# A change to a kernel

A Trainium2 kernel in raw Bass for eight cores. Each change is traced through the code before it is run; then its result is given, and at the end why.

## The inputs

The reference program's inputs, by name, type and shape, before any split over the cores:

~~~text
x: float32 [64, 64, 64, 32]
L0_conv_w1r: float32 [32, 32, 16, 16, 16]
L0_conv_w1i: float32 [32, 32, 16, 16, 16]
L0_conv_w2r: float32 [32, 32, 16, 16, 16]
L0_conv_w2i: float32 [32, 32, 16, 16, 16]
L0_conv_w3r: float32 [32, 32, 16, 16, 16]
L0_conv_w3i: float32 [32, 32, 16, 16, 16]
L0_conv_w4r: float32 [32, 32, 16, 16, 16]
L0_conv_w4i: float32 [32, 32, 16, 16, 16]
L1_conv_grid: float32 [12]
L1_conv_W: float32 [32, 8]
L2_conv_W: float32 [4, 3, 3, 32, 32]
L2_conv_b: float32 [4, 32]
L3_conv_W: float32 [32, 32, 32, 32]
~~~

## The kernel

This version passes the check below. Parts that the changes do not touch are left out, as marked.

~~~python
from contextlib import ExitStack
import concourse.bass as bass
from concourse import mybir
F32 = mybir.dt.float32
BF16 = mybir.dt.bfloat16
ALU = mybir.AluOpType
ACT = mybir.ActivationFunctionType
AX_X = mybir.AxisListType.X
D = H = W = 64
C = 32
G = 16
PAIR = 2
NP = D // PAIR
CORES = 8
OWN = D // CORES
OP = OWN // PAIR
PARTS = 2
PART_PAIRS = OP // PARTS
M = 16
KH = 2 * M
KHP = M + 1
KW = M
M3 = 32
KNOTS, BASES, ORDER = 12, 8, 3
# ... lines 25 to 35 left out
    def sb(self, name, shape, dt=F32):
        return self.ctx.enter_context(self.nc.sbuf_tensor(f"{self.tag}_{name}", shape, dt, side=self.side))
    def ps(self, name, cols=512):
        return self.ctx.enter_context(self.nc.psum_tensor(f"{self.tag}_{name}", [128, cols], F32))
    def sem(self, name):
        return self.ctx.enter_context(self.nc.semaphore(f"{self.tag}_{name}"))
# ... lines 42 to 102 left out
def row_variance_tensor(pe, st, i):
    pe.wait_ge(st.s_sq, i + 1)
    for d2 in range(PAIR):
        ins = pe.matmul(st.pv[:, d2 * 32:d2 * 32 + 32], st.var[:, d2, :],
# ... lines 107 to 113 left out
        self.bn = [pl.sb(f"bn{p}", [128, G, 6]) for p in range(2)]
        self.sums = pl.sb("sums", [128, 2, G])
        self.avg_in = pl.sem("avg_in")
        self.minus_mean = [pl.sb(f"minus_mean{p}", [128, G]) for p in range(2)]
        self.dev = pl.sb("dev", [128, G, 2])
        self.dev2 = pl.sb("dev2", [128, G, 2])
        self.sq2 = pl.sb("sq2", [128, G, 2])
        self.ve = pl.sb("ve", [128, 2, G])
        self.turned = [pl.sb(f"turned{p}", [128, PAIR * G]) for p in range(2)]
        self.root = [pl.sb(f"root{p}", [128, PAIR]) for p in range(4)]
        self.rstd = pl.sb("rstd", [128, PAIR, 2 * G])
        self.mhalf = pl.sb("mhalf", [128, PAIR])
        self.avg = pl.sb("avg", [128, 128])
        self.pmv = pl.ps("pmv")[:, 0:2 * G]
        self.s_bn, self.s_ms, self.s_pmv = pl.sem("s_bn"), pl.sem("s_ms"), pl.sem("s_pmv")
        self.s_mean, self.s_dev, self.s_dev2 = pl.sem("s_mean"), pl.sem("s_dev"), pl.sem("s_dev2")
        self.s_sq2, self.s_sq = pl.sem("s_sq2"), pl.sem("s_sq")
        self.s_ve, self.s_turn, self.s_root = pl.sem("s_ve"), pl.sem("s_turn"), pl.sem("s_root")
        self.s_rstd, self.s_mh = pl.sem("s_rstd"), pl.sem("s_mh")
class Layer0:
    QUARTER = NP // 4
# ... lines 135 to 146 stand in the diff
        self.w_in = [pl.sem(f"w_in{p}") for p in range(self.FIRST)]
        self.fd, self.ed = pl.sb("fd", [128, 128]), pl.sb("ed", [128, 2, 128])
        self.diag = pl.sb("diag", [128, 8])
        self.tables_in = pl.sem("tables_in")
        self.z_out = [pl.sem(f"z_out{p}") for p in range(self.ZBUFS)]
        self.read = 0
    def read_back(self, eng, spectra_dram, lo, hi, cut=0, cuts=1):
        for p in range(self.ZBUFS):
            eng.wait_ge(self.z_out[p], 64 * ((hi + self.ZBUFS - 1 - p) // self.ZBUFS))
        quarter, width = lo // self.QUARTER, KW * 1024 // cuts
# ... lines 157 to 174 stand in the diff
        turn, slot = divmod(half - self.FIRST, self.RING)
        return slot, (half - self.FIRST if turn == 0 else half - self.RING), turn + 2
    def weights_of(self, half):
        slot = self.place(half)[0]
        return self.once[slot - self.RING] if slot >= self.RING else self.w_buf[slot]
    def load_weights(self, eng, half):
        eng.dma_start(self.weights_of(half)[:, :], self.weights[half]).then_inc(self.w_in[self.place(half)[0]], 16)
    def load_piece(self, eng, half, piece):
        eng.dma_start(self.weights_of(half)[piece::self.PIECES], self.weights[half][piece::self.PIECES]
                      ).then_inc(self.w_in[self.place(half)[0]], 16)
    def loaded(self, half):
        slot, _, times = self.place(half)
        return self.w_in[slot], 16 * (self.PIECES + times - 1)
def phase_forward(nc, x, consts, spectra_dram, l0):
    with ExitStack() as ctx:
        pl = Places(nc, ctx, "A")
        BUFS = 5
        last, (once, turned) = l0.w_buf[l0.EARLY], l0.once
        X = [once[:, 0:ROW], once[:, ROW:2 * ROW], last[:, 0:ROW], last[:, ROW:2 * ROW], pl.sb("x4", [128, ROW])[:]]
# ... lines 194 to 200 stand in the diff
        P_z = [[pl.ps(f"pz{p}{half}") for half in range(2)] for p in range(2)]
        st = ForwardStats(pl)
        s_const = pl.sem("const")
        x_in = [pl.sem(f"x_in{p}") for p in range(BUFS)]
        z_out = l0.z_out
        s_xn = {"act": pl.sem("xn_act"), "pool": pl.sem("xn_pool")}
        s_h, s_rows, s_w, s_z = pl.sem("h"), pl.sem("rows"), pl.sem("w"), pl.sem("z")
        xv = x.rearrange("(n d) h w c -> n h d (w c)", d=PAIR)
        block = ctx.enter_context(nc.Block())
        STEPS = NP + 3
        BANKS = [(0, 6), (6, 11), (11, 16)]
        ON_ACT = 8
        PIECE_AT = {2 + 7 * i // 4: divmod(i, l0.PIECES) for i in range(l0.EARLY * l0.PIECES)}
        READ_AT = {hi + 4 + cut: (hi - l0.QUARTER, hi, cut) for hi in (8, 16, 24) for cut in range(4)}
        def store(eng, n, signs):
            p, (quarter, at) = n % ZBUFS, divmod(n, l0.QUARTER)
            eng.wait_ge(s_z, 2 * (n + 1))
# ... lines 218 to 227 stand in the diff
                sp.dma_start(X[s % BUFS], xv[s]).then_inc(x_in[s % BUFS], 16)
            load(0)
            sp.dma_start(st.avg[:], consts["avg"]).then_inc(st.avg_in, 16)
            load(1)
            for dst, name in ((fh, "fh0"), (fw, "fw0")):
                sp.dma_start(dst[:], consts[name]).then_inc(s_const, 16)
            load(2)
            for s in range(STEPS):
                if s + 3 < NP:
                    if s + 3 >= BUFS:
                        for e in s_xn.values():
                            sp.wait_ge(e, s + 3 - BUFS + 1)
                    load(s + 3)
                if s == 4:
                    for dst, name in ((l0.fd, "fd0"), (l0.ed, "ed0"), (l0.diag, "diag8")):
                        sp.dma_start(dst[:], consts[name]).then_inc(l0.tables_in, 16)
                if NP - 2 <= s <= NP:
                    for e in s_xn.values():
# ... lines 246 to 273 stand in the diff
                lo, hi = BANKS[b]
                act.wait_ge(s_h, len(BANKS) * n + b + 1)
                if b == 0 and n >= 2:
                    act.wait_ge(s_w, n - 1)
                act.activation(rows[n % 2][:, lo:hi].rearrange("p g r n -> p (g r n)"),
                               P_h[b][:, 0:(hi - lo) * 2 * PAIR * KHP], ACT.Copy).then_inc(s_rows, 1)
            for s in range(NP + 1):
                if s >= 1:
                    keep_rows(s - 1, 0)
                if s < NP:
                    act.wait_ge(st.s_mean, s + 1)
                    if s >= 2:
                        act.wait_ge(s_h, len(BANKS) * (s - 1))
                    for g in range(ON_ACT):
                        ins = act.activation(XN[s % 2][:, g * 128:g * 128 + 128].rearrange("p (c w) -> p c w", c=2),
                                             X[s % BUFS].rearrange("p (w g c) -> p g c w", g=G, c=2)[:, g],
                                             ACT.Identity, bias=st.minus_mean[s % 2][:, g:g + 1])
                    ins.then_inc(s_xn["act"], 1)
# ... lines 292 to 298 stand in the diff
                pool.wait_ge(st.s_turn, n + 1)
                if n >= 4:
                    pool.wait_ge(st.s_rstd, PAIR * (n - 3))
                pool.tensor_tensor(st.root[n % 4][:], st.turned[n % 2][:, 0:PAIR], st.mhalf[:], ALU.pow).then_inc(st.s_root, 1)
            pool.memset(st.mhalf[:], -0.5).then_inc(st.s_mh, 1)
            pool.wait_ge(st.s_mh, 1)
            for n in range(NP):
                pool.wait_ge(st.s_mean, n + 1)
                if n >= 2:
                    pool.wait_ge(s_h, len(BANKS) * (n - 1))
                pool.tensor_tensor(XN[n % 2][:, ON_ACT * 128:].rearrange("p (g c w) -> p g c w", c=2, w=W),
                                   X[n % BUFS].rearrange("p (w g c) -> p g c w", g=G, c=2)[:, ON_ACT:],
                                   st.minus_mean[n % 2][:, ON_ACT:].unsqueeze(2).unsqueeze(3)
                                   .broadcast_to([128, G - ON_ACT, 2, W]), ALU.add).then_inc(s_xn["pool"], 1)
                if n >= 1:
                    root(n - 1)
            root(NP - 1)
        @block.vector
        def _(dve):
            def spectra(m):
                p = m % ZBUFS
                dve.wait_ge(st.s_root, m + 1)
                if m >= 1:
                    dve.wait_ge(s_z, 2 * m)
                for d2 in range(PAIR):
                    dve.transpose(st.rstd[:, d2], st.root[m % 4][:, d2:d2 + 1].broadcast_to([128, 2 * G])
# ... lines 325 to 334 stand in the diff
            for s in range(STEPS):
                k, m = s - 1, s - 3
                if s < NP:
                    dve.wait_ge(x_in[s % BUFS], 16 * (s // BUFS + 1))
                    xg = X[s % BUFS].rearrange("p (w g c) -> p g w c", g=G, c=2)
                    for g in range(G):
                        ins = dve.bn_stats(st.bn[s % 2][:, g, :], xg[:, g])
                    ins.then_inc(st.s_bn, 1)
                    dve.wait_ge(st.s_bn, s + 1)
                    dve.tensor_tensor(st.sums[:, 0], st.bn[s % 2][:, :, 1], st.bn[s % 2][:, :, 4], ALU.add).then_inc(st.s_ms, 1)
                if m >= 0:
                    spectra(m)
                if s <= NP:
                    dve.wait_ge(st.s_pmv, s + 1)
                if s < NP:
                    dve.tensor_tensor(st.dev[:, :, :], st.bn[s % 2][:, :, 1::3], st.pmv[:, 0:G].unsqueeze(2).broadcast_to([128, G, 2]),
                                      ALU.subtract).then_inc(st.s_dev, 1)
                if 0 <= k < NP:
                    if k >= 1:
                        dve.wait_ge(st.s_turn, k)
                    dve.tensor_scalar(st.ve[:], st.pmv[:, G:2 * G].unsqueeze(1).broadcast_to([128, 2, G]), 1.0 / W, EPS,
                                      ALU.mult, ALU.add).then_inc(st.s_ve, 1)
                if s < NP:
# ... lines 358 to 360 left out
                if 0 <= k < NP:
# ... lines 362 to 365 left out
                if s < NP:
                    dve.wait_ge(st.s_dev2, s + 1)
                    dve.tensor_tensor(st.sq2[:, :, :], st.dev2[:, :, :], st.bn[s % 2][:, :, 2::3], ALU.add).then_inc(st.s_sq2, 1)
                    if s >= 2:
                        for e in s_xn.values():
# ... lines 371 to 375 left out
        def _(pe):
            pe.wait_ge(st.avg_in, 16)
            def averages(s):
                lo, hi = (0 if s < NP else G), (2 * G if s >= 1 else G)
                if s < NP:
# ... lines 381 to 387 left out
                pe.matmul(st.pmv[:, lo:hi], st.avg[:, :], st.sums[:].rearrange("p a g -> p (a g)")[:, lo:hi],
                          start=True, stop=True).then_inc(st.s_pmv, 1)
            def over_h(n, b):
                if b == 0:
                    pe.wait_ge(s_xn["act"], n + 1)
                    pe.wait_ge(s_xn["pool"], n + 1)
                if n >= 1:
                    pe.wait_ge(s_rows, len(BANKS) * (n - 1) + b + 1)
                lo, hi = BANKS[b]
                width = 2 * PAIR * KHP
                for g in range(lo, hi):
                    ins = pe.matmul(P_h[b][:, (g - lo) * width:(g - lo + 1) * width], XN[n % 2][:, g * 128:g * 128 + 128],
                                    fh[:, :], start=True, stop=True)
                ins.then_inc(s_h, 1)
            def over_w(n):
                pe.wait_ge(s_rows, len(BANKS) * (n + 1))
                if n >= 2:
                    pe.wait_ge(s_z, 2 * (n - 1))
                for half in range(2):
                    for ri in range(2):
                        ins = pe.matmul(P_z[n % 2][half][:, 0:8 * PAIR * KHP], fw[:, ri, :],
                                        rows[n % 2][:, half * 8:half * 8 + 8, ri], start=(ri == 0), stop=(ri == 1))
                ins.then_inc(s_w, 1)
            for s in range(NP + 2):
                if s <= NP:
                    averages(s)
                if s == 1:
                    pe.wait_ge(s_const, 32)
                if 1 <= s <= NP:
                    over_h(s - 1, 0)
                if s >= 2:
                    over_w(s - 2)
# ... lines 420 to 430 stand in the diff
        R = [pl.sb(f"r{p}", [128, 4, 2, C]) for p in range(2)]
        Y = [(pl, Places(nc, ctx, "B", side="right"))[p].sb(f"y{p}", [128, 2, 4, 4, C]) for p in range(2)]
        P_d = pl.ps("pd", 2 * 512)
        P_m = [pl.ps(f"pm{p}", 2 * 512) for p in range(2)]
        P_y = [pl.ps(f"py{p}") for p in range(2)]
        s_zero = [pl.sem(f"zero{p}") for p in range(2)]
        s_turned, s_f, s_mm, s_cross = pl.sem("turned"), pl.sem("f"), pl.sem("mm"), pl.sem("cross")
        s_r, s_b, s_y = pl.sem("r"), pl.sem("b"), pl.sem("y")
# ... lines 439 to 445 stand in the diff
            eng.wait_ge(s_y, 8 * g + 8)
            for kg in groups:
                eng.dma_start(dst[g, kg], Y[g % 2][kg * 32:kg * 32 + 2 * OWN].rearrange("p h k w o -> p h k (w o)")
                              ).then_inc(y_out[g % 2], 16)
        def operands(eng, copy, share, kw):
            eng.wait_ge(s_f, kw + 1)
            if kw < 2:
                eng.wait_ge(s_zero[kw], 1)
            else:
                eng.wait_ge(s_mm, 4 * (kw - 1))
            for k4 in (share, 2 + share):
                for rq in range(4):
                    role, q = divmod(rq, 2)
                    to = (2 * q + role) * 32
                    copy(SZ[kw % 2][to:to + 32, k4, :, :, q, :], banks[k4 * 32:k4 * 32 + 32, :, rq]
# ... lines 461 to 470 stand in the diff
                sp.wait_ge(s_mm, before + 1)
                l0.load_weights(sp, u)
                if u == l0.FIRST + 2 * l0.RING:
                    keep.spread_taps(sp)
                if before > l0.RING:
                    for to, src, sem in others[0:4]:
                        sp.dma_start(to, src).then_inc(sem, 16)
                    others = others[4:]
            store_images(sp, TILES // 8 - 1, range(2, 4))
# ... lines 480 to 492 stand in the diff
        @block.scalar
        def _(act):
            def copy(dst, src):
                return act.activation(dst, src, ACT.Copy)
            def keep_rows(t):
                kw, hh = divmod(t, 2)
                g, p = kw // 4, kw // 4 % 2
                act.wait_ge(s_b, t + 1)
                if g >= 2 and t % 8 == 0:
                    act.wait_ge(y_out[p], 64)
# ... lines 503 to 510 stand in the diff
                    operands(act, copy, 0, t // 2 + 1)
                if t >= 1:
                    keep_rows(t - 1)
            keep_rows(TILES - 1)
            for p in range(2):
                act.wait_ge(y_out[p], 128)
        @block.vector
        def _(dve):
            def sums(t, half):
                u = 2 * t + half
                dve.wait_ge(s_mm, u + 1)
                if u >= 1:
                    dve.wait_ge(s_r, u)
                dve.tensor_tensor(cross[:], P_m[half][:, :].rearrange("p (n b) -> p n b", b=8),
                                  l0.diag[:].unsqueeze(1).broadcast_to([128, 128, 8]), ALU.mult).then_inc(s_cross, 1)
                dve.wait_ge(s_cross, u + 1)
                if t >= 2:
                    dve.wait_ge(s_b, t - 1)
# ... lines 529 to 537 stand in the diff
                sums(t, 0)
                if t % 2 == 0 and t // 2 + 1 < KW:
                    operands(dve, lambda d, s: dve.tensor_copy(d, s), 1, t // 2 + 1)
                sums(t, 1)
                keep.make(dve, t)
# ... lines 543 to 549 stand in the diff
                for kg in range(KH // 4):
                    ins = pe.matmul(P_d[:, kg * 128:kg * 128 + 128],
                                    T[:, 4 * kg:4 * kg + 4].rearrange("p h c -> p (h c)"), l0.fd[:, :],
                                    start=True, stop=True)
                ins.then_inc(s_f, 1)
            def products(t, half):
                u = 2 * t + half
                kw, hh = divmod(t, 2)
                if hh == 0:
                    for e in range(2):
                        pe.wait_ge(s_keep[e], 8 * kw + 4 * (half + 1))
                pe.wait_ge(*l0.loaded(u))
                if u >= 2:
                    pe.wait_ge(s_cross, u - 1)
                w = l0.weights_of(u)[:].rearrange("p (k g s f) -> p k g s f", k=2, g=4, s=2)
                for k2 in range(2):
                    for s in range(2):
                        at = k2 * 512 + s * 256
                        for kg in range(4):
                            ins = pe.matmul(P_m[half][kg * 32:kg * 32 + 32, at:at + 256],
                                            SZ[kw % 2][:, 2 * half + k2, hh * 4 + kg, 2 * s:2 * s + 2]
                                            .rearrange("p r q b -> p (r q b)"), w[:, k2, kg, s],
# ... lines 572 to 582 left out
            for t in range(TILES):
                products(t, 0)
                if t % 2 == 0 and t // 2 + 1 < KW:
# ... lines 586 to 590 left out
class LayerConstants:
    KG = KNOTS // 4
    def __init__(self, nc, ctx, while_made, consts, params):
        pl, tmp = Places(nc, ctx, "K", side="right"), Places(nc, while_made, "M", side="right")
# ... lines 595 to 622 left out
    def loads(self):
# ... lines 624 to 630 left out
        for dst, name in ((self.gh, "gh0"), (self.gw, "gw0"), (self.fh, "fh3"), (self.fw, "fw3"), (self.ident, "ident"),
                          (self.gavg, "gavg"), (self.gsum, "gsum"), (self.avg, "avg"), (self.var, "var"), (self.dc, "dc3")):
            jobs.append((dst[:], self.consts[name], self.s_const))
# ... lines 634 to 679 left out
    def conv_bias(self, dve):
        self.own_channel(dve, self.bias)
        pairs = self.BT[:].rearrange("q (g e) -> q g e", e=2)
        self.link(dve, dve.tensor_reduce(self.both[:], pairs, AX_X, ALU.add))
        self.link(dve, dve.scalar_tensor_tensor(pairs, self.both[:].unsqueeze(2).broadcast_to([128, G, 2]), -0.5, pairs,
                                                ALU.mult, ALU.add))
        self.own_channel(dve, self.apart)
    def knot_products(self, dve):
# ... lines 688 to 690 left out
        def gap(a, b):
            lo = KNOTS * a + b
            return flat[:, lo:lo + (KNOTS + 1) * (BASES - 1) + 1:KNOTS + 1]
# ... lines 694 to 729 left out
def phase_images(nc, x, keep, conv3_w, images_dram, spectra3_dram, mixed_dram, out):
    with ExitStack() as ctx:
        pl = Places(nc, ctx, "C")
        KG = keep.KG
        gh, gw, fh, fw, ident, gavg, gsum = keep.gh, keep.gw, keep.fh, keep.fw, keep.ident, keep.gavg, keep.gsum
        SG, WC, CA, CB, apart = keep.SG, keep.WC, keep.CA, keep.CB, keep.apart
        low, high, shut, dc = keep.low, keep.high, keep.shut, keep.dc
        mid, f0, slope0 = keep.gk[:, MID:MID + 1], keep.f0, keep.slope0
# ... lines 738 to 747 left out
        Z = [pl.sb(f"z{p}", [128, G, PAIR * M3]) for p in range(2)]
# ... lines 749 to 752 left out
        st = RowStats(pl, P_s, keep.avg, keep.var)
# ... lines 754 to 771 left out
        z_out = [pl.sem(f"z_out{p}") for p in range(2)]
# ... lines 773 to 780 left out
        first_in, first_pool = [[pl.sem(f"{name}{b}") for b in range(4)] for name in ("first_in", "first_pool")]
# ... lines 782 to 790 left out
        TURNS, GROUPS = M3 // 4, M3 // 8
# ... lines 792 to 811 left out
        def first(i):
            return i == 0
        def last(i):
# ... lines 815 to 819 left out
        for i in range(OP):
            if not end(i):
                TAKEN.append(("back0", i + 2, 2))
            if not first(i):
# ... lines 824 to 826 left out
            if last(i):
                TAKEN.append(("mix3", 0, 2))
            if not first(i):
                TAKEN.append(("spectra3", i - 1, 2))
        TAKEN += [("mix3", 2, 2), ("rows3", OP - 1, 4), ("spectra3", OP - 1, 2)]
        TURN_OF = {(what, i): sum(t[2] for t in TAKEN[:at]) for at, (what, i, _) in enumerate(TAKEN)}
# ... lines 833 to 855 left out
        def copied(eng, i, b):
            if i == 0:
                eng.wait_ge(first_in[b], 16 * (11 if b == 0 else ON_SP))
# ... lines 859 to 862 left out
        def copies(eng, i, lo, hi, at, cols, sem):
            for k, w4 in [divmod(n, 4) for n in range(lo, hi)]:
                eng.dma_start(TT[k * C:k * C + C, w4, at:at + cols], XT[i % 3][w4 * C:w4 * C + C, at:at + cols]
                              ).then_inc(sem, 16)
        def load_images(eng, i, images):
            for d2 in images:
                eng.dma_start(IM[i % 2][d2 * 64:d2 * 64 + 64], images_dram[i * PAIR + d2].rearrange("r k f -> (r k) f")
                              ).then_inc(im_in[i % 2], 16)
        def store_z(eng, i, p, channels):
# ... lines 872 to 874 left out
            for c2 in channels:
                for ri in range(2):
                    lo = c2 * 64 + ri * 32
                    at = i % PART_PAIRS * PAIR * M3
                    eng.dma_start(spectra3_dram[i // PART_PAIRS, :, :, c2, ri, at:at + PAIR * M3],
                                  Z[p][lo:lo + 32]).then_inc(z_out[p], 16)
        def load_spectra3(eng, e, u, turns, bands):
            for p in range(2):
                eng.wait_ge(z_out[p], 64 * (e + 1))
# ... lines 884 to 896 left out
        def load_mixed(eng, i, images):
            eng.wait_ge(mixed_out[i // PART_PAIRS], 16 * 4)
            at = i % PART_PAIRS * PAIR
            for d2 in images:
                for ri in range(2):
                    eng.dma_start(IM3[i][d2 * 64 + ri * 32:d2 * 64 + ri * 32 + 32].rearrange("p (k n) -> p k n", k=4),
                                  mixed_dram[i // PART_PAIRS, :, :, ri, at + d2]).then_inc(im3_in[i], 16)
        def rows3_part(i, b2, d2):
            return AI3[i % 2][:, 8 * b2:8 * b2 + 8].rearrange("q g (h d) -> q (g h) d", d=PAIR)[:, :, d2]
# ... lines 906 to 917 left out
        def _(sp):
# ... lines 919 to 936 left out
            for b in range(4):
                copies(sp, 0, 0, 6 if b == 0 else ON_SP, b * 512, 512, first_in[b])
# ... lines 939 to 947 left out
            for d2 in range(PAIR):
                sp.wait_ge(s_y, 4 * OP)
                sp.dma_start(gh[d2 * 64:d2 * 64 + 64], keep.consts["gh3"]).then_inc(table3_in, 16)
            sp.dma_start(gw3[:], keep.consts["gw3"]).then_inc(table3_in, 16)
# ... lines 952 to 973 left out
        def _(pool):
            pool.memset(st.mhalf[:, :, :], -0.5).then_inc(st.s_mh, 1)
            pool.wait_ge(st.s_mh, 1)
            def channel_root(i):
                pool.wait_ge(s_ve1, i + 1)
                if not first(i):
# ... lines 980 to 999 left out
            for i in range(OP):
                if not last(i):
# ... lines 1002 to 1006 left out
                if not first(i):
# ... lines 1008 to 1010 left out
        def _(act):
            def rows_back(i):
                for l in range(2):
                    k, before, use = bank_of("back0", i, l)
                    act.wait_ge(ring, use)
                    if l == 0 and not first(i):
# ... lines 1017 to 1027 left out
            def rows3(i, parts):
                for l in parts:
                    k, before, use = bank_of("rows3", i, l)
                    act.wait_ge(ring, use)
                    if l == 0 and not first(i):
# ... lines 1033 to 1039 left out
            def square(i, n):
                if n >= 4 or not first(i):
# ... lines 1042 to 1057 left out
            def rows3_back(i):
                for b2 in range(2):
# ... lines 1060 to 1062 left out
                    for d2 in range(1 if i == PART_PAIRS else PAIR):
                        act.activation(rows3_part(i, b2, d2), H3[b2][d2][:, :], ACT.Copy).then_inc(s_ai3, 1)
# ... lines 1065 to 1069 left out
            copies(act, 0, 6, 11, 0, 512, first_in[0])
            turned(1, (0, 1, 2, 3))
            for i in range(OP):
                for n in range(TILES):
# ... lines 1074 to 1076 left out
                    if n in (5, 6, 7) and not first(i):
                        after_conv(i - 1, {5: (0,), 6: (1, 2), 7: (3,)}[n])
                    if n in (9, 10) and not first(i):
# ... lines 1080 to 1082 left out
                    if n == 11 and last(i):
# ... lines 1084 to 1101 left out
        def _(dve):
# ... lines 1103 to 1111 left out
            def normalise(i):
                xi = XT[i % 3].rearrange("q (w h d) -> q d w h", h=H, d=PAIR)
                for half in range(2):
# ... lines 1115 to 1117 left out
                    for d2 in range(PAIR):
                        ins = dve.bn_stats(bn1[:, d2, half * 6:half * 6 + 6], xi[:, d2, half * 8:half * 8 + 8])
# ... lines 1120 to 1140 left out
            def scale_in(i):
# ... lines 1142 to 1148 left out
                for d2 in range(PAIR):
                    dve.tensor_scalar(xi[:, d2], xi[:, d2], middle[:, d2:d2 + 1], rstd1[:, d2:d2 + 1],
# ... lines 1151 to 1153 left out
            def spectra(i):
                p = i % 2
                if later(i):
                    dve.wait_ge(z_out[p], 64 * (i // 2))
# ... lines 1158 to 1161 left out
                for l in range(2):
                    k, before, use = bank_of("spectra3", i, l)
                    dve.wait_ge(ring, use)
                    dve.tensor_tensor(Z[p][:, l * 8:l * 8 + 8].rearrange("q g (d h) -> q g d h", d=PAIR),
# ... lines 1166 to 1168 left out
            def clamp(i, n):
# ... lines 1170 to 1172 left out
                if n >= 3 or not first(i):
# ... lines 1174 to 1176 left out
            def add_spline(i, b):
# ... lines 1178 to 1184 left out
                for d2 in range(PAIR):
                    dve.scalar_tensor_tensor(ub[:, d2], ui[:, d2], slope[p][:, d2:d2 + 1], xi[:, d2], ALU.add,
                                             ALU.mult).then_inc(s_ub, 1)
                dve.wait_ge(s_sum, TILES * i + KG * b + KG)
                for d2 in range(PAIR):
                    dve.wait_ge(s_ub, 8 * i + 2 * b + d2 + 1)
                    dve.scalar_tensor_tensor(xi[:, d2], fi[:, d2], level[p][:, d2:d2 + 1], ub[:, d2], ALU.add, ALU.add,
                                             accum_out=sum2[:, b, d2:d2 + 1]).then_inc(s_x2, 1)
            def signs(i):
# ... lines 1194 to 1198 left out
                if not first(i):
                    dve.wait_ge(s_cv, 4 * i)
                for d2 in range(PAIR):
                    dve.tensor_scalar(SG[:, :, PAIR:PAIR + PAIR * H].rearrange("q w (h d) -> q d w h", d=PAIR)[:, d2],
                                      XT[i % 3].rearrange("q (w h d) -> q d w h", h=H, d=PAIR)[:, d2],
                                      bar[:, d2:d2 + 1], 0.5, ALU.is_ge, ALU.subtract).then_inc(s_sg, 1)
# ... lines 1205 to 1215 left out
            for i in range(OP):
                if not first(i):
                    add_spline(i - 1, 3)
                if not last(i):
                    normalise(i + 1)
                if not first(i):
                    signs(i - 1)
                if not last(i):
# ... lines 1224 to 1227 left out
                if not last(i):
# ... lines 1229 to 1231 left out
                if not last(i):
# ... lines 1233 to 1236 left out
                if not first(i):
# ... lines 1238 to 1244 left out
                if not first(i):
# ... lines 1246 to 1249 left out
                if not first(i):
                    row_stats_end(dve, st, i - 1, (i - 1) % 2)
                if not last(i):
                    for n in range(3):
                        clamp(i + 1, n)
                if not first(i):
                    spectra(i - 1)
# ... lines 1257 to 1261 left out
            spectra(OP - 1)
# ... lines 1263 to 1278 left out
        def _(pe):
            def back0(i):
# ... lines 1281 to 1285 left out
                for g in range(8):
                    for ri in range(2):
                        for d2 in range(PAIR):
                            rows = slice(d2 * 64, d2 * 64 + 64)
                            ins = pe.matmul(PB[d2][ri * 64:ri * 64 + 64, g * 64:g * 64 + 64], IM[i % 2][rows, g::8],
                                            gh[rows, ri * 64:ri * 64 + 64], start=True, stop=True,
                                            tile_position=(d2 * 64, ri * 64))
                            if g == 7 and ri == 1:
# ... lines 1294 to 1305 left out
            def turn(i, blocks):
                if blocks[0] == 0:
                    pe.wait_ge(s_x1, 4 * i + 4)
                for b in blocks:
# ... lines 1310 to 1312 left out
                    for n in range(4):
                        at = (4 * b + n) * 128
                        ins = pe.transpose(PB[k][:, n * 128:n * 128 + 128], X[i % 2][:, at:at + 128], ident[:, :])
                    ins.then_inc(ring, 1)
            def mean1_tensor(i):
                pe.wait_ge(s_ms1, i + 1)
                if not first(i):
# ... lines 1320 to 1324 left out
            def conv(i, b):
                if b == 0:
                    pe.wait_ge(s_sg, 2 * i + 2)
                lo, bank = b * 512, block_bank("x3", i, b)
                blocks = range(max(4 * b - 1, 0), min(4 * b + 5, 16))
                for blk in blocks:
                    c0 = max((4 * blk - 1) * C, lo)
                    c1 = min((4 * blk + 5) * C, lo + 512)
                    off = (4 * blk - 1) * C
                    for dh in range(3):
                        ins = pe.matmul(bank[:, c0 - lo:c1 - lo], SG[:, blk, PAIR * dh:PAIR * dh + 128],
# ... lines 1336 to 1338 left out
            def forward3(i, parts):
                if parts[0] == 0:
                    pe.wait_ge(s_x3, 4 * i + 4)
                for l in parts:
                    k, before, use = bank_of("rows3", i, l)
                    pe.wait_ge(free[k], before)
                    for n in range(8):
                        at = (8 * l + n) * W
                        for ri in range(2):
                            ins = pe.matmul(PB[k][ri * 64:ri * 64 + 64, n * 64:n * 64 + 64], X3[i][:, at:at + W],
                                            fh[:, ri * 64:ri * 64 + 64], start=True, stop=True, tile_position=(0, ri * 64))
# ... lines 1350 to 1363 left out
            def turn_back(i, b):
                pe.wait_ge(s_x2, 8 * i + 2 * b + 2)
                block_free(pe, "x3", i, b)
                for n in range(4):
                    at = (4 * b + n) * 128
                    ins = pe.matmul(block_bank("x3", i, b)[:, n * 128:n * 128 + 128], XT[i % 3][:, at:at + 128], ident[:, :],
                                    start=(n == 0), stop=False, is_transpose=True, skip_group_check=True)
                ins.then_inc(s_t, 1)
            def add_up(i, n):
                b, g = n // KG, n % KG
                squared(pe, i, n)
                if g == 0 and (n > 0 or not first(i)):
# ... lines 1376 to 1381 left out
                if g == 0 and (n > 0 or not first(i)):
# ... lines 1383 to 1390 left out
            def mix3(e, u):
# ... lines 1392 to 1400 left out
                for t in range(2):
                    for h in range(M3):
                        at, row = (t * TURNS + h // 4) * C, h % 4 * 32
                        ins = pe.matmul(bank[row:row + 32, at:at + C],
                                        XD[:, 2 * u + t].rearrange("q k n h -> q (k n) h")[:, :, h], WD[2 * u + t][:, h],
                                        start=True, stop=True, tile_position=(0, row))
                ins.then_inc(s_mix if e else ring, 1)
            def over_h3(i, b2):
# ... lines 1409 to 1419 left out
                for g in range(8):
                    for ri in range(2):
                        for d2 in range(PAIR):
                            rows, part = slice(d2 * 64, d2 * 64 + 64), slice(ri * 64, ri * 64 + 64)
                            ins = pe.matmul(H3[b2][d2][part, g * 64:g * 64 + 64], IM3[i][rows, 8 * b2 + g::16],
                                            gh[rows, part], start=True, stop=True, tile_position=(d2 * 64, ri * 64))
                            if g == 7 and ri == 1:
# ... lines 1427 to 1449 left out
            for i in range(OP):
                for n in range(TILES):
                    add_up(i, n)
                    if n == 0 and not first(i):
                        mean2_tensor(i - 1)
                    if n == 0 and not end(i) and not first(i):
                        back0(i + 2)
                    if n == 1 and not last(i):
                        mean1_tensor(i + 1)
                    if n == 1 and not first(i):
                        turn_back(i - 1, 1)
                        turn_back(i - 1, 2)
                    if n == 2 and not last(i):
                        variance1_tensor(i + 1)
                    if n == 2 and not first(i):
                        conv(i - 1, 0)
                    if n == 3 and not first(i):
                        conv(i - 1, 1)
                        conv(i - 1, 2)
                    if n == 4 and not first(i):
# ... lines 1470 to 1473 left out
                    if n in (6, 7) and not first(i):
                        forward3(i - 1, {6: (0, 1), 7: (2, 3)}[n])
                    if n == 8 and not first(i):
# ... lines 1477 to 1479 left out
                    if n in (8, 9) and last(i):
                        mix3(0, n - 8)
                    if n == 9 and not first(i):
                        row_variance_tensor(pe, st, i - 1)
                    if n == 10 and not first(i):
# ... lines 1485 to 1523 left out
def tables():
    import numpy as np
    kd = np.r_[0:M, -M:0]
    n = np.arange(D)
    full = 2 * D - 1
# ... lines 1529 to 1536 left out
    ch, sh = cis(np.arange(KHP), n, full)
    ck, sk = cis(np.r_[0:M, -1:-M - 1:-1], n, full)
    c, s = cis(kd, n, full)
    back = inverse_rows(c, s).reshape(2, 2, 2, M // 2, 2, D)
    depth_back = np.zeros((4, 2, 2, M // 2, 2, 4, 4, D))
    for kg in range(4):
        depth_back[kg, :, :, :, :, kg, :2] = back.transpose(0, 2, 3, 1, 4, 5)
    depth_back = depth_back.reshape(128, 2, 4, 2, 2, D).transpose(0, 1, 2, 3, 5, 4)
    out = {"fh0": forward_rows(ch, sh, sc), "gh0": np.tile(inverse_rows(ck, sk), (2, 1)), "ed0": depth_back}
    fre = np.concatenate([c.T, s.T])
    fim = np.concatenate([-s.T, c.T])
    roles = np.stack([np.stack([fre, fim], -1), np.stack([-fim, fre], -1)], 1)
    depth = roles.reshape(128, 2, 2, 2, 8, 2).transpose(0, 1, 3, 2, 5, 4).reshape(128, 128)
    quarter, at, part = np.meshgrid(np.arange(4), np.arange(D // 4), np.arange(2), indexing="ij")
    out["fd0"] = np.zeros((128, 128))
    out["fd0"][4 * (D // 4 * part + at) + quarter] = depth[part * D + quarter * (D // 4) + at]
    cw, sw = cis(np.arange(KW), n, full)
# ... lines 1554 to 1556 left out
    weight = np.where(np.arange(KW) == 0, 1.0, 2.0)[:, None] * sc
    out["gw0"] = np.concatenate([np.einsum("kw,oq->kowq", weight * t, np.eye(4)).reshape(64, 256) for t in (cw, -sw)])
    k3 = np.arange(M3)
    c3, s3 = cis(k3, n, H)
    out["fh3"] = forward_rows(c3, s3)
    out["gh3"] = inverse_rows(c3, s3)
    out["fw3"] = np.stack([np.stack([c3, -s3]), np.stack([s3, c3])]).transpose(0, 3, 1, 2).reshape(128, 64)
    weight = np.where(k3 == 0, 1.0, 2.0)[:, None] / (H * W)
    order = k3.reshape(M3 // 4, 4).T.reshape(-1)
    out["gw3"] = np.concatenate([np.einsum("kw,oq->kowq", (weight * t)[order], two).reshape(64, 128) for t in (c3, -s3)])
    image = np.kron(np.ones((64, 64)), np.eye(2))
    out["avg"] = image / 128
    out["var"] = np.stack([np.repeat((np.arange(128) % 2 == d)[:, None], 128, 1) / (H * W * 2.0)
                           for d in range(2)], 1)
    group = (np.arange(128) % 32) // 2
    same = (group[:, None] == group[None, :]).astype(float)
    out["gavg"] = same / 32
    out["gsum"] = same / (H * W * 2.0)
    out["ident"] = np.eye(128)
    out["dc3"] = np.zeros((128, 128))
    out["dc3"][:, 0::64] = -H * W / 128 * (H * W * 2.0)
    out["diag8"] = (np.arange(128)[:, None] % 8 == np.arange(8)[None, :]).astype(float)
    return {k: np.ascontiguousarray(v, dtype=np.float32) for k, v in out.items()}
# ... lines 1580 to 1586 stand in the diff
    params = (args["L1_conv_grid"], args["L1_conv_W"], args["L2_conv_W"], args["L2_conv_b"])
    with ExitStack() as kept:
        with ExitStack() as ctx:
            with ExitStack() as once:
# ... lines 1591 to 1597 stand in the diff
    import numpy as np
    tiles = np.empty((KW, 2, 2, 2, 2, 2, 2, G // 2, 2, 4, 2, C, M // 2), np.float32)
    for n in range(4):
        dh, hh = divmod(n, 2)
        for role, part in enumerate("ri"):
            w = np.asarray(inputs[f"L0_conv_w{n + 1}{part}"])
            if hh == 1:
                w = w[:, :, :, ::-1]
            w = w.reshape(2, G // 2, 2, C, 2, M // 2, 4, 2, 2, KW)
            tiles[:, hh, :, :, role, :, :, :, :, :, dh] = w.transpose(9, 7, 4, 0, 2, 1, 8, 6, 3, 5)
    return tiles.reshape(4 * KW, 128, 4096)
def kernel(**inputs):
    import numpy as np
    import concourse.bacc as bacc
    from concourse.bass_utils import run_bass_kernel_spmd
    nc = bacc.Bacc("TRN2", target_bir_lowering=False, num_devices=1)
    arrays, args, consts = {}, {}, {}
    def shared(key, name, array):
        arrays[name] = array
        return nc.dram_tensor(name, array.shape, F32, kind="ExternalInput").ap()
    for key in _WHOLE:
# ... lines 1619 to 1631 left out
    for core in range(CORES):
# ... lines 1633 to 1637 left out
~~~

## The check

Each version is built for the chip and then run in the instruction-level simulator with its race detector on. The run must end, and the outputs must be finite and agree with the reference within bounds. A version can fail by a data race, a semaphore race, a deadlock, NaN or inf, wrong values, a read of memory that it has not written, or a refusal by the build. The simulator fills memory that was never written with NaN and refuses most reads of bytes that still belong to an earlier tile.

## Change 1, to the kernel above

~~~diff
--- before.py
+++ after.py
@@ -135,12 +135,12 @@
     RING, EARLY = 5, 4
     FIRST = RING + 2
     PIECES = 4
-    ZBUFS = 4
+    ZBUFS, MOVED = 4, 8
     def __init__(self, nc, ctx, once, weights):
         pl = Places(nc, ctx, "L0")
         self.weights = weights
         self.modes = pl.sb("modes", [128, KW * 1024])
-        self.modes_in, self.first_in, self.rest_in = pl.sem("modes_in"), pl.sem("first_in"), pl.sem("rest_in")
+        self.modes_in, self.moved = pl.sem("modes_in"), [pl.sem(f"moved{p}") for p in range(self.ZBUFS)]
         self.w_buf = [pl.sb(f"w{p}", [128, 4096]) for p in range(self.RING)]
         right = Places(nc, once, "L0", side="right")
         self.once = [right.sb(f"once{p}", [128, 4096]) for p in range(self.FIRST - self.RING)]
@@ -157,18 +157,19 @@
         rows = PAIR * (hi - lo)
         at, many = 0, 2 * rows
         eng.dma_start(self.modes[4 * at + quarter:4 * (at + many - 1) + quarter + 1:4, cut * width:(cut + 1) * width],
-                      spectra_dram[quarter].rearrange("r d h k f -> (r d) (h k f)")
+                      spectra_dram[quarter].rearrange("r d k s f -> (r d) (k s f)")
                       [at:at + many, cut * width:(cut + 1) * width]).then_inc(self.modes_in, 16)
         self.read += 1
-    def read_few(self, eng, spectra_dram, lo, hi, ri, first, last, sem):
+    def row_of(self, image, ri):
+        quarter, at = divmod(image, D // 4)
+        return 4 * (ri * D // 4 + at) + quarter
+    def all_in(self, eng):
+        eng.wait_ge(self.modes_in, 16 * self.read)
+        self.moved_in(eng, NP)
+    def moved_in(self, eng, pairs):
         for p in range(self.ZBUFS):
-            eng.wait_ge(self.z_out[p], 64 * ((hi + self.ZBUFS - 1 - p) // self.ZBUFS))
-        quarter, many = lo // self.QUARTER, PAIR * (hi - lo)
-        at = ri * D // 4 + PAIR * (lo % self.QUARTER)
-        start = 4 * at + quarter
-        dst = self.modes[start:start + 4 * (many - 1) + 1:4, :].rearrange("p (a f) -> p a f", a=4)
-        src = spectra_dram[quarter].rearrange("r d h k f -> (r d) (h k f)")[at:at + many].rearrange("p (a f) -> p a f", a=4)
-        eng.dma_start(dst[:, :, first * 256:last * 256], src[:, :, first * 256:last * 256]).then_inc(sem, 16)
+            ours = [n for n in range(NP - self.MOVED, pairs) if n % self.ZBUFS == p]
+            eng.wait_ge(self.moved[p], 16 * 8 * len(ours))
     def place(self, half):
         if half < self.FIRST:
             return half, None, 1
@@ -194,7 +195,7 @@
         XN = [turned[:, p * ROW:(p + 1) * ROW] for p in range(2)]
         rows = [pl.sb(f"rows{p}", [128, G, 2, PAIR * KHP]) for p in range(2)]
         ZBUFS = l0.ZBUFS
-        Z = [pl.sb(f"z{p}", [128, PAIR, 2, KHP, G // 2]) for p in range(ZBUFS)]
+        Z = [pl.sb(f"z{p}", [128, PAIR, KHP, 2, G // 2]) for p in range(ZBUFS)]
         fh = pl.sb("fh", [128, 2 * PAIR * KHP])
         fw = pl.sb("fw", [128, 2, 128])
         P_h = [pl.ps(f"ph{b}") for b in range(3)]
@@ -218,10 +219,20 @@
             for sign in signs:
                 for ri in range(2):
                     lo = sign * 64 + ri * 32
-                    dst = spectra_dram[quarter, ri, at * PAIR:(at + 1) * PAIR, :, :, sign * 128:sign * 128 + 128]
-                    eng.dma_start(dst.rearrange("d a k f -> k (d a) f"),
-                                  Z[p][lo:lo + 32, :, :, sign:sign + M].rearrange("k d a h g -> k (d a) (h g)")
+                    dst = spectra_dram[quarter, ri, at * PAIR:(at + 1) * PAIR, :, sign]
+                    eng.dma_start(dst.rearrange("d k f -> k d f"),
+                                  Z[p][lo:lo + 32, :, sign:sign + M].rearrange("k d h a g -> k d (h a g)")
                                   ).then_inc(z_out[p], 16)
+        def move(eng, n, sign):
+            eng.wait_ge(s_z, 2 * (n + 1))
+            for ri in range(2):
+                lo = sign * 64 + ri * 32
+                for d2 in range(PAIR):
+                    row = l0.row_of(n * PAIR + d2, ri)
+                    dst = l0.modes[row:row + 1, :].rearrange("o (k f) -> o k f", k=32)
+                    eng.dma_start(dst[:, :, sign * 256:sign * 256 + 256],
+                                  Z[n % ZBUFS][lo:lo + 32, d2, sign:sign + M].rearrange("k h a g -> k (h a g)")
+                                  ).then_inc(l0.moved[n % ZBUFS], 16)
         @block.sync
         def _(sp):
             def load(s):
@@ -246,28 +257,21 @@
                         sp.wait_ge(e, NP - 3)
                     for piece in ((0,), (1,), (2, 3))[s - NP + 2]:
                         l0.load_piece(sp, l0.EARLY, piece)
-                if s == NP + 1:
-                    for e in s_xn.values():
-                        sp.wait_ge(e, NP)
-                    l0.load_piece(sp, l0.RING, 0)
-                if s >= 3:
-                    store(sp, s - 3, (0, 1) if s - 3 < NP - 1 else (0,))
+                if 3 <= s < NP + 3 - l0.MOVED:
+                    store(sp, s - 3, (0, 1))
+                if s >= NP + 3 - l0.MOVED:
+                    for sign in (0, 1) if s - 3 < NP - 2 else (0,):
+                        move(sp, s - 3, sign)
                 if s in PIECE_AT:
                     l0.load_piece(sp, *PIECE_AT[s])
                 if s in READ_AT:
                     lo, hi, cut = READ_AT[s]
                     l0.read_back(sp, spectra_dram, lo, hi, cut, 4)
-                if s == NP:
-                    for ri in range(2):
-                        for k in (0, KW // 2):
-                            l0.read_few(sp, spectra_dram, NP - 8, NP - 4, ri, k, k + KW // 2, l0.modes_in)
-                            l0.read += 1
-                if s == NP + 1:
-                    for ri in range(2):
-                        for k in (0, KW // 2):
-                            l0.read_few(sp, spectra_dram, NP - 4, NP - 2, ri, k, k + KW // 2, l0.modes_in)
-                            l0.read += 1
-                    l0.load_piece(sp, l0.RING, 1)
+            for e in s_xn.values():
+                sp.wait_ge(e, NP)
+            for piece in range(l0.PIECES):
+                l0.load_piece(sp, l0.RING, piece)
+            l0.moved_in(sp, NP - 2)
         @block.scalar
         def _(act):
             def keep_rows(n, b):
@@ -292,7 +296,8 @@
                 if s >= 1:
                     keep_rows(s - 1, 1)
                     keep_rows(s - 1, 2)
-            store(act, NP - 1, (1,))
+            for n in (NP - 2, NP - 1):
+                move(act, n, 1)
         @block.gpsimd
         def _(pool):
             def root(n):
@@ -325,10 +330,14 @@
                                   ).then_inc(st.s_rstd, 1)
                 dve.wait_ge(st.s_rstd, PAIR * (m + 1))
                 dve.wait_ge(s_w, m + 1)
-                if m >= ZBUFS:
-                    dve.wait_ge(z_out[p], 64 * (m // ZBUFS))
+                stored = len([n for n in range(min(m, NP - l0.MOVED)) if n % ZBUFS == p])
+                if stored:
+                    dve.wait_ge(z_out[p], 64 * stored)
+                moved = len([n for n in range(NP - l0.MOVED, m) if n % ZBUFS == p])
+                if moved:
+                    dve.wait_ge(l0.moved[p], 16 * 8 * moved)
                 for half in range(2):
-                    dve.tensor_tensor(Z[p][:, :, half].rearrange("p d h g -> p g d h"),
+                    dve.tensor_tensor(Z[p][:, :, :, half].rearrange("p d h g -> p g d h"),
                                       P_z[m % 2][half][:, 0:8 * PAIR * KHP].rearrange("p (g d h) -> p g d h", g=8, d=PAIR),
                                       st.rstd[:, :, half * 8:half * 8 + 8].rearrange("p d g -> p g d").unsqueeze(3)
                                       .broadcast_to([128, 8, PAIR, KHP]), ALU.mult).then_inc(s_z, 1)
@@ -420,11 +429,10 @@
                 if 1 <= s <= NP:
                     over_h(s - 1, 1)
                     over_h(s - 1, 2)
-def phase_depth(nc, l0, keep, spectra_dram, images_dram):
+def phase_depth(nc, l0, keep, images_dram):
     with ExitStack() as ctx:
         pl = Places(nc, ctx, "B")
         TILES, HALVES = 2 * KW, 4 * KW
-        READS = l0.read
         T = pl.sb("t", [128, KH, C])
         SZ = [pl.sb(f"sz{p}", [128, 4, 8, 4, 2, 8]) for p in range(2)]
         cross = pl.sb("cross", [128, 128, 8])
@@ -439,7 +447,8 @@
         s_keep = [pl.sem(f"keep{e}") for e in range(2)]
         y_out = [pl.sem(f"y_out{p}") for p in range(2)]
         block = ctx.enter_context(nc.Block())
-        spectra = l0.modes[:].rearrange("p (a k h g) -> p k a h g", k=KW, a=4, g=8)
+        spectra = l0.modes[:].rearrange("p (c k h a g) -> p k c h a g", c=2, k=KW, a=2, g=8)
+        spread = T[:].rearrange("p h (a c g) -> p c h a g", a=2, c=2)
         banks = P_d[:].rearrange("p (kh rq n m) -> p kh rq n m", kh=8, rq=4, m=8)
         dst = images_dram.rearrange("d r (h g k) (w f) -> w g (d r) h k f", h=2, g=4, w=KW // 4)
         def store_images(eng, g, groups):
@@ -461,10 +470,8 @@
                          ).then_inc(s_keep[share], 1)
         @block.sync
         def _(sp):
-            l0.read_few(sp, spectra_dram, NP - 2, NP, 0, 0, 2, l0.first_in)
-            l0.read_few(sp, spectra_dram, NP - 2, NP, 0, 2, KW, l0.rest_in)
-            for half, piece in ((l0.RING, 2), (l0.RING, 3), *((l0.RING + 1, n) for n in range(l0.PIECES))):
-                l0.load_piece(sp, half, piece)
+            for piece in range(l0.PIECES):
+                l0.load_piece(sp, l0.RING + 1, piece)
             others = keep.loads()
             for u in range(l0.FIRST, HALVES):
                 before = l0.place(u)[1]
@@ -480,13 +487,11 @@
         @block.gpsimd
         def _(pool):
             pool.memset(SZ[1][:], 0.0).then_inc(s_zero[1], 1)
-            pool.wait_ge(l0.modes_in, 16 * READS)
-            pool.wait_ge(l0.first_in, 32)
+            l0.all_in(pool)
             for kw in range(1, KW):
-                if kw == 2:
-                    pool.wait_ge(l0.rest_in, 32)
                 pool.wait_ge(s_f, kw)
-                pool.tensor_copy(T[:].rearrange("p h (a g) -> p a h g", a=4), spectra[:, kw]).then_inc(s_turned, 1)
+                for c in range(2):
+                    pool.tensor_copy(spread[:, c], spectra[:, kw, c]).then_inc(s_turned, 1)
                 if kw == 4:
                     pool.wait_ge(s_mm, l0.FIRST)
                     keep.clear(pool)
@@ -503,8 +508,6 @@
                 copy(Y[p][:, hh, :, kw % 4], P_y[t % 2][:, 0:128].rearrange("p (k o) -> p k o", k=4)).then_inc(s_y, 1)
                 if t % 8 == 7:
                     store_images(act, t // 8, range(4) if t < TILES - 1 else range(2))
-            l0.read_few(act, spectra_dram, NP - 2, NP, 1, 0, 2, l0.first_in)
-            l0.read_few(act, spectra_dram, NP - 2, NP, 1, 2, KW, l0.rest_in)
             operands(act, copy, 0, 0)
             for t in range(TILES):
                 if t % 2 == 0 and t // 2 + 1 < KW:
@@ -529,9 +532,9 @@
                 dve.tensor_reduce(R[t % 2][:, 2 * half:2 * half + 2].rearrange("p k s o -> p (k s o)"), cross[:],
                                   AX_X, ALU.add).then_inc(s_r, 1)
             dve.memset(SZ[0][:], 0.0).then_inc(s_zero[0], 1)
-            dve.wait_ge(l0.modes_in, 16 * READS)
-            dve.wait_ge(l0.first_in, 32)
-            dve.tensor_copy(T[:].rearrange("p h (a g) -> p a h g", a=4), spectra[:, 0]).then_inc(s_turned, 1)
+            l0.all_in(dve)
+            for c in range(2):
+                dve.tensor_copy(spread[:, c], spectra[:, 0, c]).then_inc(s_turned, 1)
             dve.wait_ge(l0.tables_in, 48)
             operands(dve, lambda d, s: dve.tensor_copy(d, s), 1, 0)
             for t in range(TILES):
@@ -543,7 +546,7 @@
         @block.tensor
         def _(pe):
             def transform(kw):
-                pe.wait_ge(s_turned, kw + 1)
+                pe.wait_ge(s_turned, 2 * kw + 2)
                 if kw >= 1:
                     for e in range(2):
                         pe.wait_ge(s_keep[e], 8 * kw)
@@ -1580,7 +1583,7 @@
 def build(nc, args, consts, out):
     def scratch(name, shape):
         return nc.dram_tensor(name, shape, F32).ap()
-    spectra = scratch("spectra", [4, 2, D // 4, 2, 32, 256])
+    spectra = scratch("spectra", [4, 2, D // 4, 32, 2, 256])
     images = scratch("images", [OWN, 2, KH, KW * C])
     spectra3 = scratch("spectra3", [PARTS, M3, G, 2, 2, PART_PAIRS * PAIR * M3])
     mixed = scratch("mixed", [PARTS, M3, 4, 2, PART_PAIRS * PAIR, M3 // 4 * C])
@@ -1591,7 +1594,7 @@
                 l0 = Layer0(nc, ctx, once, args["L0_conv_w"])
                 phase_forward(nc, args["x"], consts, spectra, l0)
             keep = LayerConstants(nc, kept, ctx, consts, params)
-            phase_depth(nc, l0, keep, spectra, images)
+            phase_depth(nc, l0, keep, images)
         phase_images(nc, args["x_own"], keep, args["L3_conv_W"], images, spectra3, mixed, out)
 _WHOLE = ["x", "L1_conv_grid", "L1_conv_W", "L2_conv_W", "L2_conv_b"]
 def weight_tiles(inputs):
~~~

### Trace

1. Hunks in order.
   - `Layer0`: adds `MOVED = 8` and the semaphores `moved[0..3]`; drops `first_in` and `rest_in`.
   - `read_back` flattens DRAM rows as `(k s f)`. `read_few` is removed. `row_of`, `all_in` and `moved_in` are added.
   - `Z` becomes `[128, PAIR, KHP, 2, G//2]`.
   - `store` has a new row layout. `move` copies `Z` straight into `modes`.
   - SP loop: stores for n=0..23, moves for n=24..31, all pieces of half 5 after the loop, then `moved_in(sp, NP - 2)`.
   - ACT: moves sign 1 of n=30 and n=31.
   - DVE: new waits before writing `Z`, and a new output view.
   - Depth phase: views `spectra` and `spread`, two copies per kw, PE wait `2 * kw + 2`, waits through `all_in`, no `spectra_dram` argument.
   - `build`: `spectra` becomes `[4,2,16,32,2,256]`.

2. Layout of a `modes` row. One row holds KW*1024 = 16384 words. DRAM gives k 32 × sign 2 × 256, also 16384. The 256 words are h 16, a 2, g 8, from `"k d h a g -> k d (h a g)"`. In `Z` the strides are h 16, a 8, g 1 and d 272, so the merge is legal and contiguous. The depth view `"p (c k h a g) -> p k c h a g"` has c=2, k=16, a=2, g=8, hence h = 32, which is (sign, h16). The stored k of 32 splits as (c, kw). The old view had a=4 as (half, c), and `T` as `(a g)` with a=4. The new `spread` uses `(a c g)`, so channel = half*16 + c*8 + g, as before. The values close.

3. DVE output. `Z[p][:, :, :, half].rearrange("p d h g -> p g d h")` has free sizes 8, 2, 17 with steps 1, 272, 16. The input is (g d h) with the same sizes. It has three free dimensions, fp32, SBUF output, one PSUM input and one SBUF input. Legal.

4. Rows of `move`. Image 48 (n=24, d2=0) gives divmod(48,16) = (3,0), so row 3 for ri=0 and row 67 for ri=1. Image 63 gives (3,15): rows 63 and 127. `read_back` for quarter q writes `4*r+q` with r = ri*16+d. The formula is the same, and `fd0` uses `4 * (D // 4 * part + at) + quarter`. Quarters 0 to 2 come from DRAM (`READ_AT` for hi=8, 16, 24), so all 128 partitions are filled: 96 by read-back and 32 by moves. For each moved row, sign 0 fills words 0..255 of each 512 and sign 1 fills 256..511, for 32 k. Complete.

5. Is the `move` operand pair legal? The destination is `[1,32,256]` in one partition, the source `[32,256]` over 32 partitions. Element order is (k, f) on both sides. The Trainium skill's DMA page warns against later SBUF dimensions that step partitions; here the destination's later step is 512 words inside one row, ending at 31*512+512 = 16384, within the row. Unequal shapes of equal count already occur in `load`: `X` is 128 partitions by ROW, `xv[s]` is 64 × 2 × 2048. SBUF to SBUF on SP occurs in `copies`. No refusal is seen.

6. Counts for `moved`. One n has 2 signs × 2 ri × 2 d2 = 8 DMAs, 128. SP issues both signs for n=24..29 and sign 0 for 30 and 31; ACT runs `for n in (NP - 2, NP - 1)` with sign 1. No DMA is missing or doubled. Final values are 256 on each p, which `moved_in(eng, NP)` requires.

7. Can a wait on `moved` be met by the wrong increments? At m=28 DVE waits `moved[0] >= 128`, and only n=24 can have incremented it, since move 28 waits for `s_z >= 58`, which follows DVE's write. For p=2, n=30's increments can begin only after DVE's wait for n=26 at m=30. So SP's final 128 on `moved[2]` means all of n=26. For p=0 it asks 256, all of n=24 and 28. Closed.

8. Store counts. m=4: stored=1, 64. m=24: stored=6, 384, moved=0. m=31: stored=6 and moved=1. `read_back` at hi=24 asks 64*((27-p)//4) = 384 for each p, and the n=23 stores are issued at s=26, before s=28. `modes_in` gets 12 DMAs, 192 = 16*`read`. The depth phase is traced after the forward phase, so `read` is 12 there.

9. Overwriting `Z` in the forward phase: the waits of steps 7 and 8 cover every reuse. Both `s_z` increments of a pair are required before store or move, so both interleaved halves are present.

10. Are n=30 and n=31 still reading `Z` when the forward phase frees it? SP waits only for n up to 29, and ACT does not wait. Offsets from the common left base, with ROW taken as 2048: `x4` 0..8192; `rows` 8192..16896 (4352 each); `Z0` 16896..19072; `Z1` ..21248; `Z2` ..23424; `Z3` ..25600. Depth phase: `T` 0..4096; `SZ0` ..12288; `SZ1` ..20480; `cross` ..24576; `R0` ..25600; `R1` ..26624. `pool.memset(SZ[1][:], 0.0)` lands on `Z0` and `Z1`, whose last readers are n=28 and 29. SP waits for exactly those before leaving the block, and the block end holds Pool back, as it must already for `rows`. `Z2` and `Z3` lie under `cross` and `R0`. Their first writes are in `sums(0, 0)`, after `l0.all_in(dve)`. DVE's earlier memset touches only `SZ0`. Closed.

11. Half 5 pieces. They write `once[0]`, which is `X[0]` and `X[1]`, last used at n=30 and 31. The line `for e in s_xn.values(): sp.wait_ge(e, NP)` precedes all four; DVE's statistics come before `s_mean` and so before `s_xn`. The count is 4*16 = 64 on `w_in[5]`, and `loaded(5)` asks 64. Half 6 still gets its four pieces in the depth phase, after PE has finished with `XN`.

12. Deadlock? SP at s=27 issues move 24 after `s_z >= 50`; DVE needs it only for m=28, in its step 31. SP's `load(31)` at s=28 needs `s_xn >= 27`, independent of m=28. ACT's moves come after its loop, and DVE never waits for n=30 or 31 in this phase. `all_in` waits on DMAs already issued. No cycle.

13. `s_turned`. DVE raises it to 2 for kw=0; Pool for kw=1 first waits `s_f >= 1`, which follows PE's wait for 2. At kw=15 the value is 32 and PE waits 32. The two copies write disjoint `T` words, and `s_f` protects `T` from overwriting. Each Pool copy reads no output of the other, so the Q7 ordering warning in the Trainium skill's GPSIMD page does not apply.

14. Removed waits. SP and ACT lost the `z_out` waits at the depth start. SP first writes `once[1]` there, ACT first writes `SZ[0]` after `s_f` and `s_zero[0]`. Neither touches `Z2` or `Z3`. Nothing printed still names `first_in`, `rest_in` or `read_few` of `l0`. Semaphores grow by two, small.

15. Concurrent writes to `modes`: quarter 2 read-backs (partitions 4r+2) run beside moves (partitions 4r+3), which are disjoint. Different signs hit disjoint words.

16. Weighing: no fault was found. The riskiest access is the unfinished moves of n=30 and 31 out of freed `Z2` and `Z3`, closed by `l0.all_in(dve)` before `cross` is written, with `l0.moved_in(sp, NP - 2)` covering `SZ[1]`. The residual doubt is the builder's view of the one-partition destination. The forecast is a pass.

Verdict before the run: it passes the check (chance of passing: 88 in 100).

### Result

The version passed the check. It also gave the right result on a Trainium2 chip.

## Why change 1 passed

A near version failed with a data race:

~~~text
RaceCondition: Single-core race (core 0)
WRITE(B_sz1) without proper synchronization with prior op READ(A_z0) that updates L0_moved0 to 144, but this WRITE only waited on L0_moved0 >= 128. The prior op is SDMA packets on HWDGE queue of SP (qSPDynamicHW) engines 0,1,2,3,4,5,6,7,8,9,10,11,12,13,14,15 (#195 on engine 0).
Prior Instruction I-382 :  SP DMACopy wait:S[A_z]>=58 out=[dt.float32@L0_modes_set+573440:[[16384, 1], [512, 32], [1, 256]]] in=[dt.float32@A_z0_set:[[544, 32], [1, 1], [1, 256]]] queue=qSPDynamicHW mode=Copy oob_is_err=True cce_op=AluOpType.bypass single_packet=False ant_dge_precooked=False  update:S[L0_moved0]+=16
[cut]
~~~

From that version to this one:

~~~diff
--- before.py
+++ after.py
@@ -272,4 +272,5 @@
             for piece in range(l0.PIECES):
                 l0.load_piece(sp, l0.RING, piece)
+            l0.moved_in(sp, NP - 2)
         @block.scalar
         def _(act):
~~~

The risky place is the hand-over of SBUF from `phase_forward` to `phase_depth`. The last `move` DMAs still read `Z`, while `pool.memset(SZ[1][:], 0.0)` is Pool's first instruction of the depth block, ahead of `l0.all_in(pool)`. By the printed shapes, `SZ[1]` spans bytes 12288 to 20480 from the common left base. It therefore covers `Z[0]` (16896 to 19072) and part of `Z[1]`.

The near version lacked `l0.moved_in(sp, NP - 2)`. Its message names WRITE(B_sz1) against READ(A_z0). The read waits `S[A_z]>=58`, so it is n=28, and its offset 573440 is row 35, image 56, ri 0. It takes `L0_moved0` to 144, while the write was ordered only behind 128. DVE's wait inside `spectra(28)`, before it writes `Z[0]`, asks exactly that 128, the count of n=24.

The added line makes SP wait for 256 on `moved[0]` and `moved[1]`, and for 128 on the other two, before it leaves the block. The moves of n=30 and 31 stay open, but they read `Z[2]` and `Z[3]`, which lie under `cross` and `R[0]`. DVE first writes those after `l0.all_in(dve)`.

That the write was ordered only behind a count below the reader's comes from the message, and that only the full count of a DMA means all its data landed comes from the Trainium skill's DMA page.

The trace in hindsight. The forecast was right. Step 10 decided it, with the counts of steps 6 and 7: it found `SZ[1]` over `Z[0]` and `Z[1]`, named n=28 and 29 as last readers, and closed this with SP's wait. The near version's message confirms the overlap of `SZ[1]` with `Z[0]` and the n=28 reader. Step 10's "the block end holds Pool back" rests on block behaviour that is not printed, and its offsets rest on ROW "taken as 2048", a line left out. The result settles step 16's doubt about the one-partition destination: the near version's message prints it as `[[16384, 1], [512, 32], [1, 256]]`, and this version built, passed and was right on a chip.

To carry over. When a change makes DMAs read a phase's buffers up to its end, map each buffer onto the next phase's allocations, and check that the first write there, an early memset included, follows the full completion count of the last read.
